# A change to a kernel

A Trainium2 kernel in raw Bass. Each change is traced through the code before it is run; then its result is given, and at the end why.

## The inputs

The reference program's inputs, by name, type and shape:

~~~text
L0_attn_hidden_states: float32 [8, 1024, 256]
L0_attn_norm_w: float32 [256]
L0_attn_norm_b: float32 [256]
L0_attn_in_proj_w: float32 [256, 1024]
L0_attn_conv_w: float32 [512, 4]
L0_attn_conv_b: float32 [512]
L0_attn_x_proj_w: float32 [512, 96]
L0_attn_dt_proj_w: float32 [64, 512]
L0_attn_dt_proj_b: float32 [512]
L0_attn_A_log: float32 [512, 16]
L0_attn_D_param: float32 [512]
L0_attn_out_proj_w: float32 [512, 256]
L0_ffn_w_gate: float32 [704, 256]
L0_ffn_w_up: float32 [704, 256]
L0_ffn_w_down: float32 [256, 704]
~~~

## The kernel

This version passes the check below. Parts that the changes do not touch are left out, as marked.

~~~python
from contextlib import ExitStack
import concourse.bass as bass
from concourse import mybir
ALU = mybir.AluOpType
ACT = mybir.ActivationFunctionType
AX_X = mybir.AxisListType.X
F32 = mybir.dt.float32
BF16 = mybir.dt.bfloat16
P = 128
EPS = 1e-5
QBLOCK = 16
BELOW_ONE = 1.0 - 2.0**-23
# ... lines 13 to 44 left out
CHUNKS = 4
# ... lines 46 to 52 left out
class MixerConstants:
    def __init__(self, a, D, DI, XP):
        KD = D // P
        self.w_in = a.sb("w_in", [P, KD, 2 * DI])
        self.w_x = a.sb("w_x", [P, CHUNKS, XP])
        self.w_dt = a.sb("w_dt", [RANK, DI])
        self.w_out = a.sb("w_out", [P, CHUNKS, D])
        self.cw = a.sb("conv_w", [P, CHUNKS, TAPS])
        self.cb = a.sb("conv_b", [P, CHUNKS])
        self.dtb = a.sb("dt_b", [P, CHUNKS])
        self.dpar = a.sb("d_param", [P, CHUNKS])
# ... lines 64 to 66 left out
        self.conv_diag = a.sb("conv_diag", [P, CHUNKS, TAPS, P])
        self.d_diag = a.sb("d_diag", [P, CHUNKS, P])
# ... lines 69 to 75 left out
        self.zeros = a.sb("zeros", [P, CHUNKS, TAPS - 1])
class Preparation:
    PARTS = ((0, 4), (4, 8), (8, 11))
    def __init__(self, nc, ctx, psum, ident, wgu, wd, wgu_out, wd_out, stored, const, weights, params, at):
# ... lines 80 to 83 left out
        F, D = self.w_gate.shape
# ... lines 85 to 119 left out
        self.mixer_loads = 16 * (6 + 3 * CHUNKS + 2 * (D // P))
# ... lines 121 to 159 left out
    def block_scales(self, dve, w):
        V = self.nc.vector
        m, s, r = self.amax[w], self.scale[w], self.recip[w]
        dve.wait_ge(self.loaded[w], 64 if w == 1 else 16)
        self.dve_then(dve, V.tensor_reduce(m[:, :], blocks(self.raw[w][:, :]), AX_X, ALU.max,
                                           apply_absolute_value=True))
        self.dve_then(dve, V.tensor_scalar(s[:, :], m[:, :], 1.0 / 6.0, 1e-12, ALU.mult, ALU.max))
        self.dve_then(dve, V.reciprocal(r[:, :], s[:, :]))
        V.tensor_scalar(r[:, :], r[:, :], BELOW_ONE, None, ALU.mult).then_inc(self.scales_done, 1)
    def to_grid(self, dve, w):
        V = self.nc.vector
        xs, k = self.xn[w][:, :], self.square[w][:, :]
        dve.wait_ge(self.squared, w + 1)
        self.dve_then(dve, V.scalar_tensor_tensor(xs, k, KNEE, xs, ALU.add, ALU.add))
        self.dve_then(dve, V.scalar_tensor_tensor(xs, k, KNEE, xs, ALU.add, ALU.subtract, reverse1=True))
        V.tensor_tensor(blocks(self.raw[w][:, :]), blocks(xs), spread(self.scale[w][:, :]), ALU.mult)\
# ... lines 176 to 199 left out
    def divide(self, pool, w):
        pool.wait_ge(self.scales_done, w + 1)
        self.nc.gpsimd.tensor_tensor(blocks(self.xn[w][:, :]), blocks(self.raw[w][:, :]), spread(self.recip[w][:, :]),
                                     ALU.mult).then_inc(self.divided, 1)
# ... lines 204 to 284 left out
    def keep_part(self, act, w):
        lo, hi = self.PARTS[w]
        for k in range(self.D // P):
            n = 2 * w + k
            act.wait_ge(self.turned, n + 1)
            self.nc.scalar.activation(self.wgu[:, k, lo * P:hi * P], self.psum[:, self.bank_of(n), 0:(hi - lo) * P],
                                      ACT.Copy).then_inc(self.kept, 1)
    def scalar(self, act, j, point):
# ... lines 293 to 310 left out
        elif at == (1, 0):
            two = self.ND * P
            for n in range(2):
                act.wait_ge(self.turned, 7 + n)
                A.activation(self.wd[:, 2 * n:2 * n + 2, :].rearrange("p k d -> p (k d)"),
                             self.psum[:, self.bank_of(6 + n), :], ACT.Copy).then_inc(self.kept, 1)
            act.wait_ge(self.turned, 9)
            last, L = self.bank_of(8), self.LASTK
            A.activation(self.wd[:, self.KD - 2, :], self.psum[:, last, 0:two], ACT.Copy)
            for half in range(2):
                ins = A.activation(self.wd[half * L:(half + 1) * L, self.KD - 1, :], self.psum[0:L, last, two:2 * two],
                                   ACT.Copy)
# ... lines 323 to 325 left out
        elif at == (2, 0):
            act.wait_ge(self.mixer_loaded, self.mixer_loads)
            A.activation(self.alog_nd[:, :].rearrange("g (n d) -> g n d", d=NCH),
                         self.alog[:, :].rearrange("g (d n) -> g n d", d=NCH), ACT.Copy).then_inc(self.alog_sorted, 1)
        elif at == (3, 1):
# ... lines 331 to 333 left out
            A.activation(const.aneg[:, :], const.aneg[:, :], ACT.Copy, scale=-1.0)
        elif point == 1 and 4 <= j < 4 + CHUNKS:
            c = j - 4
            act.wait_ge(self.ident_done, 1)
            A.activation(const.d_diag[:, c, :], self.ident[:, :], ACT.Copy, scale=const.dpar[:, c:c + 1])
            for t in range(TAPS):
                A.activation(const.conv_diag[:, c, t, :], self.ident[:, :], ACT.Copy, scale=const.cw[:, c, t:t + 1])
# ... lines 341 to 396 left out
def ffn(nc, ctx, psum, call, sig, src, dst, ident, wgu, wd,
        at, late_at=None, prep=None, stored=None, wgu_in=None, wd_in=None, dst_normed=None, const=None, ahead=None):
    T, D = src.shape[0] // (2 * P), src.shape[1]
# ... lines 400 to 446 left out
    V = nc.vector
# ... lines 448 to 491 left out
    def vector(dve, part):
        if part == FIRST:
            V.memset(eps[:, :], EPS)
            V.memset(minus[:, :], -1.0)
            V.memset(mhalf[:, :], -0.5).then_inc(sig.const_set, 1)
        def gated(t, j, i):
# ... lines 498 to 500 left out
            V.tensor_tensor(h[:, j % 2, t * F:(t + 1) * F], sg[:, t, :], psG[:, F:2 * F], ALU.mult)\
             .then_inc(sig.h_done, 1)
        def result(t, j, i):
# ... lines 504 to 508 left out
            V.scalar_tensor_tensor(y[:, (j - 2) % 4, t, :], psD[t], 0.5, x[:, (j - 2) % 8, t, :],
                                   ALU.mult, ALU.add).then_inc(sig.y_done, 1)
        def step(j, i):
            X1, X2, S, H, L, Y = (on(j, i, off) for off in (1, 2, 4, 0, -1, -2))
# ... lines 513 to 517 left out
            if S:
# ... lines 519 to 521 left out
                for t in range(2):
                    ins = V.bn_stats(stats[:, t, :], x[:, (j + 4) % 8, t, :])
                ins.then_inc(sig.stats_done, 1)
            if X1:
                dve.wait_ge(sig.xk_done, i + 2)
                if S:
# ... lines 528 to 530 left out
                V.scalar_tensor_tensor(xt[:, :], xk[:, :], KNEE, xt[:, :], ALU.add, ALU.add).then_inc(sig.xmagic_done, 1)
            if S:
# ... lines 533 to 536 left out
                for t in range(2):
                    ins = V.bn_aggr(mv[:, j % 2, t, :], stats[:, t, :])
                ins.then_inc(sig.mv_done, 1)
            if X1:
                dve.wait_ge(sig.xmagic_done, i + 2)
                V.scalar_tensor_tensor(xt[:, :], xk[:, :], KNEE, xt[:, :], ALU.add, ALU.subtract, reverse1=True)\
# ... lines 543 to 546 left out
                V.tensor_tensor(blocks(xq[:, (j + 1) % 2, :]), blocks(xt[:, :]), spread(xs[:, (j + 1) % 2, :]),
                                ALU.mult).then_inc(sig.xq_done, 1)
            if prep is not None:
                prep.vector(dve, j, 1)
            if L:
                dve.wait_ge(sig.hk_done, i)
                V.scalar_tensor_tensor(hn[:, l2, :], hk[:, :], KNEE, hn[:, l2, :], ALU.add, ALU.add)\
                 .then_inc(sig.hmagic_done, 1)
                dve.wait_ge(sig.hmagic_done, i)
                V.scalar_tensor_tensor(hn[:, l2, :], hk[:, :], KNEE, hn[:, l2, :], ALU.add, ALU.subtract, reverse1=True)\
# ... lines 557 to 559 left out
            if X2:
                dve.wait_ge(sig.xn_done, i + 3)
                V.tensor_reduce(xm[:, :], blocks(xn[:, s2, :]), AX_X, ALU.max,
                                apply_absolute_value=True).then_inc(sig.xm_done, 1)
                dve.wait_ge(sig.xm_done, i + 3)
                V.tensor_scalar(xs[:, s2, :], xm[:, :], 1.0 / 6.0, 1e-12, ALU.mult, ALU.max)\
                 .then_inc(sig.xs_done, 1)
                dve.wait_ge(sig.xs_done, i + 3)
                V.reciprocal(xr[:, :], xs[:, s2, :]).then_inc(sig.xrc_done, 1)
            if H:
                dve.wait_ge(sig.h_done, i * 2 + 2)
                V.tensor_reduce(hm[:, :], blocks(h[:, s2, :]), AX_X, ALU.max,
                                apply_absolute_value=True).then_inc(sig.hm_done, 1)
                dve.wait_ge(sig.hm_done, i + 1)
                V.tensor_scalar(hs[:, j % 4, :], hm[:, :], 1.0 / 6.0, 1e-12, ALU.mult, ALU.max)\
                 .then_inc(sig.hs_done, 1)
                dve.wait_ge(sig.hs_done, i + 1)
                V.reciprocal(hr[:, :], hs[:, j % 4, :]).then_inc(sig.hrc_done, 1)
            if X2:
# ... lines 579 to 581 left out
                V.tensor_tensor(blocks(xt[:, :]), blocks(xn[:, s2, :]), spread(xr[:, :]), ALU.mult)\
# ... lines 583 to 591 left out
            if A:
                for t in range(2):
                    ins = V.bn_aggr(ymv[:, t, :], ystats[:, t, :])
                ins.then_inc(sig.y_mv_done, 1)
            if Y and dst_normed is not None:
# ... lines 597 to 599 left out
                for t in range(2):
                    ins = V.bn_stats(ystats[:, t, :], y[:, (j - 2) % 4, t, :])
# ... lines 602 to 607 left out
    def gpsimd(pool, part):
        G = nc.gpsimd
        def step(j, i):
            if prep is not None:
                prep.gpsimd(pool, j)
            if on(j, i, 4):
# ... lines 614 to 621 left out
                G.tensor_tensor(f, m[:, :, 0], r, ALU.mult).then_inc(sig.mean_scaled, 1)
                pool.wait_ge(sig.mean_scaled, i + 5)
                G.tensor_tensor(f, f, minus[:, :], ALU.mult).then_inc(sig.shift_done, 1)
            if on(j, i, -1):
# ... lines 626 to 632 left out
                for lo, hi in ((0, LAST // QBLOCK), (LAST // QBLOCK, NH)):
                    to = hq[:, l2, 2 * lo * QBLOCK:2 * hi * QBLOCK]
                    ins = G.tensor_tensor(to.rearrange("p (t n b) -> p t n b", t=2, b=QBLOCK), of[:, :, lo:hi, :],
                                          by[:, :, lo:hi, :], ALU.mult)
                ins.then_inc(sig.hq_done, 1)
            if on(j, i, 0):
# ... lines 639 to 641 left out
                G.tensor_tensor(blocks(hn[:, j % 2, :]), blocks(h[:, j % 2, :]), spread(hr[:, :]),
                                ALU.mult).then_inc(sig.hn_done, 1)
            if dst_normed is not None and on(j, i, -3):
# ... lines 645 to 647 left out
                G.tensor_tensor(yvar[:, :], ymv[:, :, 1], const.one_eps[:, :], ALU.mult).then_inc(sig.y_var_scaled, 1)
# ... lines 649 to 653 left out
                G.tensor_tensor(yshift[:, :], ymv[:, :, 0], yrstd[:, :], ALU.mult).then_inc(sig.y_mean_scaled, 1)
                pool.wait_ge(sig.y_mean_scaled, i - 2)
                G.tensor_tensor(yshift[:, :], yshift[:, :], const.minus[:, :], ALU.mult).then_inc(sig.y_shift_done, 1)
# ... lines 657 to 664 left out
    def scalar(act, part):
        A = nc.scalar
        def keep_h(t, j, i):
# ... lines 668 to 671 left out
            A.activation(hT[:, t, 0:hi], psH[:, 0:hi], ACT.Copy).then_inc(sig.hT_kept, 1)
        def keep_x(t, j, i):
# ... lines 674 to 676 left out
            A.activation(xT[:, (j + 1) % 2, t * D:(t + 1) * D], psX[t], ACT.Copy).then_inc(sig.xT_kept, 1)
# ... lines 678 to 680 left out
        def step(j, i):
# ... lines 682 to 726 left out
            if on(j, i, 2):
                act.wait_ge(sig.xrc_done, i + 3)
                A.activation(xr[:, :], xr[:, :], ACT.Copy, scale=BELOW_ONE).then_inc(sig.xr_done, 1)
            if on(j, i, 0):
                act.wait_ge(sig.hrc_done, i + 1)
                A.activation(hr[:, :], hr[:, :], ACT.Copy, scale=BELOW_ONE).then_inc(sig.hr_done, 1)
# ... lines 733 to 836 left out
FIRST_JOBS = [("T", 0), ("P", 0), ("P", 1), ("T", 1), ("C", 0), ("C", 1), ("C", 2), ("C", 3), ("P", 2), ("P", 3),
              ("T", 2), ("X", 0), ("C", 4), ("C", 5), ("C", 6), ("C", 7), ("P", 4), ("P", 5), ("T", 3), ("X", 1),
              ("C", 8), ("C", 9), ("C", 10), ("C", 11), ("P", 6), ("P", 7), ("X", 2), ("C", 12), ("C", 13),
              ("C", 14), ("C", 15), None, ("X", 3), ("D", 0), ("D", 1), ("B", 0), ("B", 1), ("B", 2), ("B", 3), None]
FIRST_LOADS = {0: (0, 1), 5: (2,), 10: (3,)}
FIRST_SILU = {9: 0, 17: 1, 24: 2, 31: 3}
JOBS = [(0, "D", 2), (0, "D", 3), (1, "Z", 0), (2, "Z", 1), (4, "T", 0), (5, "P", 0), (6, "P", 1), (8, "O",
        0), (9, "C", 0), (10, "C", 1), (11, "C", 2), (12, "C", 3), (13, "T", 1), (13, "D", 4), (14, "P", 2),
        (15, "D", 5), (16, "P", 3), (17, "O", 1), (19, "C", 4), (20, "C", 5), (21, "X", 0), (22, "C", 6), (23,
        "C", 7), (24, "T", 2), (25, "Z", 2), (26, "Z", 3), (27, "O", 2), (28, "P", 4), (29, "P", 5), (30, "C",
        8), (31, "X", 1), (32, "D", 6), (32, "C", 9), (33, "D", 7), (34, "C", 10), (35, "C", 11), (36, "T",
        3), (36, "Z", 4), (37, "Z", 5), (38, "O", 3), (39, "P", 6), (40, "P", 7), (41, "X", 2), (42, "C", 12),
        (43, "C", 13), (44, "C", 14), (45, "C", 15), (47, "X", 3), (49, "D", 0), (49, "D", 1), (52, "B", 0),
        (52, "B", 1), (53, "B", 2), (53, "B", 3), (55, "Z", 6), (56, "Z", 7)]
PER_BATCH = {"T": 4, "P": 8, "C": 16, "X": 4, "B": 4, "D": 8, "Z": 8, "O": 4}
SILU_SLOTS = {13: 0, 26: 1, 37: 2, 45: 3}
LOAD_SLOTS = {0: (0, 1), 6: (2,), 15: (3,)}
LOG, ADD, SCALE = 2, 3, 4
CAST1, REST1, CAST2, CAST3 = 6, 7, 8, 9
SPREAD = 6
RES_SLOT = 50
SPREADS = 8
LATER = (0, 0, 0, 1)
STORE_SLOTS = {slot + 1: k for slot, kind, k in JOBS if kind == "O"}
GATE = 4
LAST_LOAD_SLOT = 48
LEAD = 2
QUAD = 6
def round_jobs(r, n_batches, full):
    out = []
    for slot, kind, k in JOBS:
        rel = {"O": -1, "Z": 0}.get(kind, 1)
        if kind == "D" and k >= 2:
            rel = 0
        if not full:
            b = r + rel
            if b < 0 or b >= n_batches:
                continue
        out.append((slot, kind, rel, k))
    return out
class Carried:
    def __init__(self, units, sync, sync_end, act, pool, pe):
        self.units = units
        self.sync, self.sync_end = sync, sync_end
        self.act, self.pool, self.pe = act, pool, pe
class Mixer:
    def __init__(self, first, last, run, first_end, early_end, late_at, late_end):
        self.first, self.last, self.run = first, last, run
        self.first_end, self.early_end, self.late_at, self.late_end = first_end, early_end, late_at, late_end
def mixer(nc, outer, psum, at, src, src_normed, dst, ident, B, const):
    N, D = src.shape
    L = N // B
    DI = CHUNKS * P
    XP = const.w_x.shape[2]
    KD = D // P
    SEL = 3 * 32
    a = Alloc(nc, outer, "mix_", at)
    def tiles(par):
        return (a.sb(f"u{par}", [P, CHUNKS, L]), a.sb(f"hnT{par}", [P, KD, L]), a.sb(f"xp{par}", [XP, L]),
                a.sb(f"bc{par}", [P, 2, L]))
    even = tiles(0)
    xin = a.sb("xin", [P, CHUNKS, TAPS - 1 + QT])
    xtok = a.sb("x_tokens", [P, 2, 2, D])
    delta = a.sb("delta", [P, L])
    du = a.sb("delta_u", [P, L])
    parts = a.sb("parts", [P, 3, L], BF16)
    early_end = a.at
    stack = a.sb("stack", [SEL, 2, 4, L], BF16)
    first_end = a.at
    u, hnT, xp, bc = zip(even, tiles(1))
    zs = a.sb("silu_z", [P, 2, L])
    late_at = a.at
    da = a.sb("decay", [P, SPREADS, L])
    w = a.sb("scan", [P, RING, L])
    late_end = a.at
    xres = a.sb("x_residual", [P, 4, 2, D])
    ps_job = [bank(psum, 0), bank(psum, 7)]
    ps_du, ps_y = psum[:, 1:5, :].rearrange("p (s h) b -> p s (h b)", s=2), bank(psum, 5, 2)
    delta_dram = nc.dram_tensor("delta_rows", [2, DI, L], F32, kind="Internal").ap()
    S = a.sem
    x_in = [S("x_in0"), S("x_in1")]
    made = {k: S("made_" + k) for k in "TPCXBDZO"}
    taken = {k: S("taken_" + k) for k in "TPCXBDZO"}
    hist = S("conv_history")
    silu_u = S("silu_u")
    log_done = S("log_done")
    exp_abs = S("exp_abs")
    delta_done = S("delta_done")
    du_done = S("du_done")
    cast1, rest1, cast2, cast3 = S("cast1_du"), S("rest1_du"), S("cast2_du"), S("cast3_du")
    stacked = [S(f"stacked_du{p}") for p in range(2)]
    delta_kept = S("delta_kept")
# ... lines 929 to 935 stand in the diff
            program(r, r, False)
    def slots(r):
        return range(58 if r == -1 else 0, 64)
    def job_list(r, full):
        before = []
        if r == -1:
            return []
        if r > 0:
            before = [(s, k, rel - 1, n) for s, k, rel, n in round_jobs(r - 1, B, False)]
        mine = round_jobs(r, B, full)
        both = before + mine
        start = len(before)
        assert start % 2 == 0
        return [(s, k, rel, n, (m % 2), both[start + m - 2][1:] if start + m >= 2 else None)
                for m, (s, k, rel, n) in enumerate(mine)]
    def nth(kind, b, n):
        return b * PER_BATCH[kind] + (n + 1)
    def core(r, full):
        return full or 0 <= r < B
    def ahead(r, R, slot, by):
        return (r, R, slot + by) if slot + by < 64 else (r + 1, R + 1, slot + by - 64)
    def chunk_turn(b, cc):
        return b * 2 + (cc // 2 if cc % 2 == 0 else (cc + 1) // 2)
    def chunk(b, c):
        return b * CHUNKS + (c + 1)
    def load_tokens(sy, b, q, first):
        if not first:
            sy.wait_ge(made["T"], b * 4 + (q - 1))
        sy.dma_start(xtok[:, q % 2, :, :],
                     src_normed[bass.ds(b * L + q * QT, QT), :].rearrange("(t p) d -> p t d", p=P))\
          .then_inc(x_in[q % 2], 16)
    def restack(sy, r, c, s):
        sy.wait_ge([cast1, cast2, cast3][s], chunk(r, c))
        for q in range(4):
            sy.dma_start(stack[32 * s:32 * s + 32, c % 2, q, :], parts[32 * q:32 * q + 32, s, :])\
              .then_inc(stacked[c % 2], 16)
    def keep_delta(sy, b, par, c):
        sy.wait_ge(delta_done, chunk(b, c))
        sy.dma_start(delta_dram[par, c * P:(c + 1) * P, :], delta[:, :]).then_inc(delta_kept, 16)
    def log_delta(act, n):
        act.wait_ge(taken["D"], n * 2)
        nc.scalar.activation(du[:, :], du[:, :], ACT.Exp, scale=-1.0).then_inc(exp_abs, 1)
        act.wait_ge(exp_abs, n)
        nc.scalar.activation(du[:, :], du[:, :], ACT.Ln, bias=1.0).then_inc(log_done, 1)
    def add_delta(pool, n):
        pool.wait_ge(log_done, n)
        nc.gpsimd.tensor_tensor(delta[:, :], delta[:, :], du[:, :], ALU.add).then_inc(delta_done, 1)
    def scale_u(pool, b, par, cc, n):
        pool.wait_ge(delta_done, n)
        pool.wait_ge(silu_u, b * 4 + 4)
        nc.gpsimd.tensor_tensor(du[:, :], delta[:, :], u[par][:, cc, :], ALU.mult).then_inc(du_done, 1)
    def part1(act, n, before):
        act.wait_ge(du_done, n)
        if before is not None:
            act.wait_ge(*before)
        nc.scalar.activation(parts[:, 0, :], du[:, :], ACT.Copy).then_inc(cast1, 1)
    def leave1(pool, n):
        pool.wait_ge(cast1, n)
        nc.gpsimd.tensor_tensor(du[:, :], du[:, :], parts[:, 0, :], ALU.subtract).then_inc(rest1, 1)
    def part2(act, n):
        act.wait_ge(rest1, n)
        nc.scalar.activation(parts[:, 1, :], du[:, :], ACT.Copy).then_inc(cast2, 1)
# ... lines 998 to 1003 stand in the diff
        nc.scalar.activation(v, v, ACT.Silu).then_inc(silu_u, 1)
    def make(pe, r, R, kind, rel, n, bank):
        b = R + rel
        par = (r + rel) % 2
        job = ps_job[bank]
        if kind == "T":
            pe.wait_ge(x_in[n % 2], 16 * (b * 2 + (n // 2 + 1)))
            for k in range(KD):
                for t in range(2):
                    ins = nc.tensor.transpose(job[:, (2 * k + t) * P:(2 * k + t + 1) * P],
                                              xtok[:, n % 2, t, k * P:(k + 1) * P], ident[:, :])
        elif kind == "P":
            q, h = divmod(n, 2)
            pe.wait_ge(taken["T"], b * 4 + (q + 1))
            for c in range(2):
                for k in range(KD):
                    ins = nc.tensor.matmul(job[:, c * QT:(c + 1) * QT],
                            const.w_in[:, k, (2 * h + c) * P:(2 * h + c + 1) * P],
                            hnT[par][:, k, q * QT:(q + 1) * QT], start=(k == 0), stop=(k == KD - 1))
        elif kind == "C":
            q, c = divmod(n, 4)
            pe.wait_ge(taken["P"], b * 8 + (2 * q + 2))
            for t in range(TAPS):
                ins = nc.tensor.matmul(job[:, 0:QT], const.conv_diag[:, c, t, :], xin[:, c, t:t + QT],
                        start=(t == 0), stop=(t == TAPS - 1))
        elif kind == "X":
            pe.wait_ge(silu_u, b * 4 + (n + 1))
            for c in range(CHUNKS):
                ins = nc.tensor.matmul(job[0:XP, 0:QT], const.w_x[:, c, :], u[par][:, c, n * QT:(n + 1) * QT],
                        start=(c == 0), stop=(c == CHUNKS - 1))
        elif kind == "B":
            which, h = divmod(n, 2)
            pe.wait_ge(taken["X"], b * 4 + 4)
            ins = nc.tensor.matmul(job, const.sel_bc[RANK:RANK + 2 * NST, which, :],
                    xp[par][RANK:RANK + 2 * NST, h * 512:(h + 1) * 512], start=True, stop=True)
        elif kind == "D":
            c, h = divmod(n, 2)
            pe.wait_ge(taken["X"], b * 4 + 4)
            ins = nc.tensor.matmul(job, const.w_dt[:, c * P:(c + 1) * P], xp[par][0:RANK, h * 512:(h + 1) * 512],
                    start=True, stop=True)
        elif kind == "Z":
            c, h = divmod(n, 2)
            pe.wait_ge(taken["T"], b * 4 + 4)
            for k in range(KD):
                ins = nc.tensor.matmul(job, const.w_in[:, k, DI + c * P:DI + (c + 1) * P],
                        hnT[par][:, k, h * 512:(h + 1) * 512], start=(k == 0), stop=(k == KD - 1))
        elif kind == "O":
            pe.wait_ge(yg_done, b * 4 + 4)
            pe.wait_ge(res_in[n], 16 * (b + 1))
            for t in range(2):
                for c in range(CHUNKS):
                    nc.tensor.matmul(job[:, t * D:(t + 1) * D], u[par][:, c, (2 * n + t) * P:(2 * n + t + 1) * P],
                      const.w_out[:, c, :], start=(c == 0), stop=False)
                ins = nc.tensor.matmul(job[:, t * D:(t + 1) * D], ident[:, :], xres[:, n, t, :], start=False, stop=True)
        ins.then_inc(made[kind], 1)
    def take(act, r, full, R, kind, rel, n, bank):
        b = R + rel
        par = (r + rel) % 2
        job = ps_job[bank]
        done = nth(kind, b, n)
        if kind != "Z":
            act.wait_ge(made[kind], done)
        if kind == "T":
            q = n
            if not (isinstance(b, int) and b < 2) and q == 0:
                act.wait_ge(made["Z"], (b - 1) * 8)
            for k in range(KD):
                ins = nc.scalar.activation(hnT[par][:, k, q * QT:(q + 1) * QT], job[:, k * QT:(k + 1) * QT],
                                   ACT.Identity, bias=const.nb[:, k:k + 1], scale=const.nw[:, k:k + 1])
            ins.then_inc(taken[kind], 1)
        elif kind == "P":
            q, h = divmod(n, 2)
            if h == 0 and q > 0:
                act.wait_ge(made["C"], b * 16 + 4 * q)
                nc.scalar.activation(xin[:, :, 0:TAPS - 1], xin[:, :, QT:QT + TAPS - 1], ACT.Copy).then_inc(hist, 1)
                act.wait_ge(hist, b * 3 + q)
            elif h == 0:
                if not (isinstance(b, int) and b == 0):
                    act.wait_ge(made["C"], b * 16)
                nc.scalar.activation(xin[:, :, 0:TAPS - 1], const.zeros[:, :, :], ACT.Copy)
            nc.scalar.activation(xin[:, 2 * h:2 * h + 2, TAPS - 1:], job.rearrange("p (c t) -> p c t", c=2),
                         ACT.Copy).then_inc(taken[kind], 1)
        elif kind == "C":
# ... lines 1087 to 1089 left out
            nc.scalar.activation(u[par][:, c, q * QT:(q + 1) * QT], job[:, 0:QT], ACT.Identity,
                         bias=const.cb[:, c:c + 1]).then_inc(taken[kind], 1)
        elif kind == "X":
            nc.scalar.activation(xp[par][:, n * QT:(n + 1) * QT], job[0:XP, 0:QT], ACT.Copy).then_inc(taken[kind], 1)
        elif kind == "B":
            which, h = divmod(n, 2)
            nc.scalar.activation(bc[par][:, which, h * 512:(h + 1) * 512], job, ACT.Copy).then_inc(taken[kind], 1)
        elif kind == "D":
            c, h = divmod(n, 2)
            if h == 0 and not (isinstance(b, int) and b * CHUNKS + c == 0):
                act.wait_ge(delta_kept, 16 * (b * CHUNKS + c))
                act.wait_ge(cast3, b * CHUNKS + c)
            nc.scalar.activation(delta[:, h * 512:(h + 1) * 512], job, ACT.Relu, bias=const.dtb[:, c:c + 1])
            nc.scalar.activation(du[:, h * 512:(h + 1) * 512], job, ACT.Abs, bias=const.dtb[:, c:c + 1])\
             .then_inc(taken[kind], 1)
        elif kind == "Z":
            c, h = divmod(n, 2)
            act.wait_ge(made[kind], done)
            if h == 0 and not (isinstance(b, int) and b * CHUNKS + c < 2):
                act.wait_ge(yg_done, b * CHUNKS + (c - 1))
            nc.scalar.activation(zs[:, c % 2, h * 512:(h + 1) * 512], job, ACT.Silu).then_inc(taken[kind], 1)
# ... lines 1111 to 1142 left out
    def first_pe(pe, k):
        if k < len(FIRST_JOBS) and FIRST_JOBS[k] is not None:
            kind, n = FIRST_JOBS[k]
            if k > 0:
                pk, pn = FIRST_JOBS[k - 1] or FIRST_JOBS[k - 2]
                pe.wait_ge(taken[pk], nth(pk, 0, pn))
            make(pe, -1, -1, kind, 1, n, 0)
    def last_sync(sy, k, normed_stored=None):
        if k == 5:
            for q in range(4):
                sy.wait_ge(out_stored[q], 16 * B)
    def last_pe(pe, k):
        if k < 2:
            pe.wait_ge(taken["Z"], B * PER_BATCH["Z"])
        elif k < 4:
            pe.wait_ge(taken["O"], nth("O", B - 1, k - 2))
        if k < 4:
            make(pe, B, B, "O", -1, k, k % 2)
        if k == 4:
            pe.wait_ge(taken["O"], B * PER_BATCH["O"])
    def last_act(act, k):
        if k < 4:
            take_output(act, B, k, k % 2)
            store_output(act, B, k)
    def nothing(eng, step=None):
        pass
    def take_output(act, R, n, bank):
        act.wait_ge(made["O"], nth("O", R - 1, n))
        nc.scalar.activation(xres[:, n, :, :], ps_job[bank].rearrange("p (t d) -> p t d", t=2),
                             ACT.Copy).then_inc(taken["O"], 1)
    def store_output(act, R, k):
        act.wait_ge(taken["O"], nth("O", R - 1, k))
        act.dma_start(dst[bass.ds((R - 1) * L + k * QT, QT), :].rearrange("(t p) d -> p t d", p=P),
                      xres[:, k, :, :]).then_inc(out_stored[k], 16)
    def run(block, after):
        @block.sync
        def _(sy):
            def spread_delta(r, R, slot):
                c, s = divmod(slot, SLOTS)
                n = R * 64 + (slot + 1)
                if s == 0:
                    sy.wait_ge(delta_kept, 16 * chunk(R, c))
                elif slot >= SPREADS or r > 0:
                    sy.wait_ge(scan_done, n - SPREADS + (1 if s == SLOTS - 1 else 0))
                row = c * P + 32 * (s % 4) + 8 * (s // 4)
                sy.dma_start(da[:, slot % SPREADS, :],
                             delta_dram[r % 2, row:row + NCH, :].unsqueeze(0).to_broadcast([NST, NCH, L]))\
                  .then_inc(spread_in[slot % SPREADS], 16)
            def program(r, R, full):
                for slot in slots(r):
                    if -1 < r < B - 1:
                        for q in LOAD_SLOTS.get(slot, ()):
                            load_tokens(sy, R + 1, q, False)
                    if r == B - 1 and slot == LAST_LOAD_SLOT:
                        sy.wait_ge(made["O"], nth("O", B - 2, 3))
                        for k in range(4):
                            sy.wait_ge(out_stored[k], 16 * 2)
                        after.sync(sy, FIRST)
                    c, s = divmod(slot, SLOTS)
                    if (c < 3 and core(r, full)) or (c == 3 and -1 < r < B - 1):
                        b, rb, cc = (R, r, c + 1) if c < 3 else (R + 1, r + 1, 0)
                        if s - LATER[c] == SCALE:
                            keep_delta(sy, b, rb % 2, cc)
                        for part, when in enumerate((CAST1, CAST2, CAST3)):
                            if s - LATER[c] == when:
                                restack(sy, b, cc, part)
                    rr, R2, at = ahead(r, R, slot, SPREAD)
                    if core(rr, full):
                        spread_delta(rr, R2, at)
            rounds(sy, program)
            for k in range(4):
                sy.wait_ge(out_stored[k], 16 * (B - 1))
            after.sync(sy, REST)
        @block.gpsimd
        def _(pool):
            G = nc.gpsimd
            def program(r, R, full):
                for slot in slots(r):
                    c, s = divmod(slot, SLOTS)
                    if core(r, full):
# ... lines 1223 to 1228 stand in the diff
                        n = chunk(b, cc)
                        if s - LATER[c] == ADD:
                            add_delta(pool, n)
                        if s - LATER[c] == SCALE:
                            scale_u(pool, b, par, cc, n)
                        if s - LATER[c] == REST1:
                            leave1(pool, n)
                        if s - LATER[c] == CAST3:
# ... lines 1237 to 1242 stand in the diff
            A = nc.scalar
            def load_residual(r, R, k):
                if r > 0:
                    act.wait_ge(out_stored[k], 16 * R)
                act.dma_start(xres[:, k, :, :],
                             src[bass.ds(R * L + k * QT, QT), :].rearrange("(t p) d -> p t d", p=P))\
                  .then_inc(res_in[k], 16)
            def program(r, R, full):
                jobs = job_list(r, full)
                for slot in slots(r):
                    c, s = divmod(slot, SLOTS)
                    for sl, kind, rel, n, bank, _ in jobs:
                        if sl == slot and kind not in "OZ":
                            take(act, r, full, R, kind, rel, n, bank)
                    rr, R2, at = ahead(r, R, slot, LEAD)
                    if core(rr, full):
                        act.wait_ge(spread_in[at % SPREADS], 16 * (R2 * (64 // SPREADS) + (at // SPREADS + 1)))
                        c2, s2 = divmod(at, SLOTS)
# ... lines 1261 to 1266 stand in the diff
                        load_residual(r, R, slot - RES_SLOT)
                    b, cc = (R, c + 1) if c < 3 else (R + 1, 0)
                    if (c < 3 and core(r, full)) or (c == 3 and -1 < r < B - 1):
                        n = chunk(b, cc)
                        if s - LATER[c] == LOG:
                            log_delta(act, n)
                        if s - LATER[c] == CAST1:
                            part1(act, n, (stacked[(cc + 1) % 2], 16 * 12 * chunk_turn(b, cc)))
                        if s - LATER[c] == CAST2:
                            part2(act, n)
                    if any(k == "Z" and sl == slot and n % 2 for sl, k, _, n, _, _ in jobs):
                        for sl, kind, rel, n, bank, _ in jobs:
                            if kind == "Z" and sl in (slot, slot - 1):
                                take(act, r, full, R, kind, rel, n, bank)
                    for sl, kind, rel, n, bank, _ in jobs:
                        if kind == "O" and sl == slot:
                            take_output(act, R, n, bank)
                    if -1 < r < B - 1 and slot in SILU_SLOTS:
# ... lines 1285 to 1298 stand in the diff
                dve.wait_ge(dbu_done, n)
                if slot >= 8 or r > 0:
                    dve.wait_ge(y_made, R * 16 + (slot - 8) // 4 + 1)
                V.tensor_tensor_scan(w[:, slot % RING, :], da[:, slot % SPREADS, :], ps_du[:, slot % 2, :], 0.0,
                                     ALU.mult, ALU.add).then_inc(scan_done, 1)
            def program(r, R, full):
                for slot in slots(r):
                    c, s = divmod(slot, SLOTS)
                    if core(r, full):
                        n = R * 64 + (slot + 1)
                        dve.wait_ge(rep_du, n)
                        if slot == 0:
# ... lines 1311 to 1323 stand in the diff
            M = nc.tensor.matmul
            def sum_quad(r, R, m, h):
# ... lines 1326 to 1332 stand in the diff
                    ins = M(y[32 * q:32 * q + 32, :], const.red[:, i, :, :].rearrange("p a b -> p (a b)"),
                            w[:, (4 * m + q) % RING, h * 512:(h + 1) * 512],
                            start=(i == 0), stop=False, skip_group_check=True)
                if i == 3:
                    ins = M(y, const.d_diag[:, c, :], u[r % 2][:, c, h * 512:(h + 1) * 512],
                            start=False, stop=True, skip_group_check=True)
                if h == 1:
                    ins.then_inc(y_made, 1)
            def replicate(r, R, slot):
                c, s = divmod(slot, SLOTS)
                i, q = divmod(s, 4)
                if s == 0:
                    pe.wait_ge(stacked[c % 2], 16 * 12 * (R * 2 + (c // 2 + 1)))
                if slot > 1 or r > 0:
                    pe.wait_ge(scan_done, R * 64 + (slot - 1))
                for h in range(2):
                    ins = M(ps_du[:, slot % 2, h * 512:(h + 1) * 512], const.sel[0:SEL, i, :],
                            stack[:, c % 2, q, h * 512:(h + 1) * 512], start=True, stop=True)
                ins.then_inc(rep_du, 1)
            def program(r, R, full):
                jobs = job_list(r, full)
                for slot in slots(r):
                    c, s = divmod(slot, SLOTS)
                    if slot == 0 and core(r, full):
                        replicate(r, R, 0)
                    if slot < 63 and core(r, full):
                        replicate(r, R, slot + 1)
                    for h in range(2):
                        m, late = divmod(slot - QUAD - h, 4)
                        if late == 0 and m >= 0 and core(r, full):
                            sum_quad(r, R, m, h)
                        if slot == QUAD + h - 4 and (full or r >= 1):
                            sum_quad(r - 1, R - 1, 15, h)
                    for sl, kind, rel, n, bank, prev in jobs:
                        if sl == slot:
                            if prev is not None:
                                pk, prel, pn = prev
                                pe.wait_ge(taken[pk], nth(pk, R + prel, pn))
                            make(pe, r, R, kind, rel, n, bank)
# ... lines 1372 to 1378 stand in the diff
    units.update({(32, 4): 40, (33, 1): 41, (33, 0): 42, (34, 0): 43, (35, 0): 44})
    first = Carried(units, first_sync, first_sync_end, first_act, first_pool, first_pe)
    last = Carried({(-1, 0): 0, (0, 1): 1, (0, 4): 2, (1, 1): 3, (2, 0): 4, (7, 0): 5},
                   last_sync, nothing, last_act, nothing, last_pe)
    return Mixer(first, last, run, first_end, early_end, late_at, late_end)
def macaron_kernel(nc, hidden, norm_w, norm_b, in_proj_w, conv_w, conv_b, x_proj_w, dt_proj_w, dt_proj_b,
                   A_log, D_param, out_proj_w, w_gate, w_up, w_down, out):
    B, L, D = hidden.shape
    F = w_gate.shape[0]
    tokens = hidden.rearrange("b l d -> (b l) d")
    result = out.rearrange("b l d -> (b l) d")
    after_ffn1 = nc.dram_tensor("after_ffn1", [B * L, D], F32, kind="Internal").ap()
    normed = nc.dram_tensor("normed_ffn1", [B * L, D], F32, kind="Internal").ap()
    after_mixer = nc.dram_tensor("after_mixer", [B * L, D], F32, kind="Internal").ap()
    with ExitStack() as ctx:
        a = Alloc(nc, ctx, "")
        ident = a.sb("ident", [P, P])
        const = MixerConstants(Alloc(nc, ctx, "mix_"), D, conv_w.shape[0], x_proj_w.shape[1])
        sig = FfnSignals(Alloc(nc, ctx, "ffn_"))
        shapes = [P, D // P, 2 * F], [P, -(-F // P), D]
        wgu_fp4 = nc.dram_tensor("w_gate_up_fp4", shapes[0], F32, kind="Internal").ap()
        wd_fp4 = nc.dram_tensor("w_down_fp4", shapes[1], F32, kind="Internal").ap()
        base = -(-nc.sbuf_base // 32) * 32
        psum = a.ps("all", [P, 8, 512])
        mix = mixer(nc, ctx, psum, base, after_ffn1, normed, after_mixer, ident, B, const)
        stored = sig.weights_stored
        with ExitStack() as of_ffn1:
            block = of_ffn1.enter_context(nc.Block())
            b = Alloc(nc, of_ffn1, "ffn1_", mix.first_end)
            wgu, wd = b.sb("w_gate_up", shapes[0]), b.sb("w_down", shapes[1])
            params = dict(norm_w=norm_w, norm_b=norm_b, in_proj_w=in_proj_w, conv_w=conv_w, conv_b=conv_b,
                          x_proj_w=x_proj_w, dt_proj_w=dt_proj_w, dt_proj_b=dt_proj_b, A_log=A_log, D_param=D_param,
                          out_proj_w=out_proj_w)
            prep = Preparation(nc, of_ffn1, psum, ident, wgu, wd, wgu_fp4, wd_fp4, stored, const,
                               (w_gate, w_up, w_down), params, base)
            assert prep.end <= mix.first_end
            one, _ = ffn(nc, of_ffn1, psum, 0, sig, tokens, after_ffn1, ident, wgu, wd, b.at, prep=prep,
                         stored=stored, dst_normed=normed, const=const, ahead=mix.first)
            @block.sync
            def _(sp):
                one.sync(sp, FIRST)
                one.sync(sp, REST)
            @block.vector
            def _(dve):
                one.vector(dve, FIRST)
                one.vector(dve, REST)
            @block.gpsimd
            def _(pool):
                one.gpsimd(pool, FIRST)
                one.gpsimd(pool, REST)
            @block.scalar
            def _(act):
                one.scalar(act, FIRST)
                one.scalar(act, REST)
            @block.tensor
            def _(pe):
                one.tensor(pe, FIRST)
                one.tensor(pe, REST)
        b = Alloc(nc, ctx, "ffn2_", base)
        wgu, wd = b.sb("w_gate_up", shapes[0]), b.sb("w_down", shapes[1])
        two, two_end = ffn(nc, ctx, psum, 1, sig, after_mixer, result, ident, wgu, wd, b.at, late_at=mix.late_at,
                           wgu_in=wgu_fp4, wd_in=wd_fp4, ahead=mix.last)
        assert two_end <= mix.late_end
        with nc.Block() as block:
            mix.run(block, two)
_INS = ["L0_attn_hidden_states", "L0_attn_norm_w", "L0_attn_norm_b", "L0_attn_in_proj_w", "L0_attn_conv_w",
        "L0_attn_conv_b", "L0_attn_x_proj_w", "L0_attn_dt_proj_w", "L0_attn_dt_proj_b", "L0_attn_A_log",
        "L0_attn_D_param", "L0_attn_out_proj_w", "L0_ffn_w_gate", "L0_ffn_w_up", "L0_ffn_w_down"]
def kernel(**inputs):
    import numpy as _np
    import concourse.bacc as _bacc
    from concourse import mybir as _mybir
    from concourse.bass_utils import run_bass_kernel_spmd as _run
    nc = _bacc.Bacc("TRN2", target_bir_lowering=False, num_devices=1,
                     dynamic_dma_scratch_size=1024)
    arrays, args = {}, []
    for name in _INS:
        a = _np.ascontiguousarray(inputs[name])
        arrays[f"in_{name}_dram"] = a
        args.append(nc.dram_tensor(f"in_{name}_dram", a.shape, _mybir.dt.from_np(a.dtype), kind="ExternalInput").ap())
# ... lines 1459 to 1463 left out
~~~

## The check

Each version is built for the chip and then run in the instruction-level simulator with its race detector on. The run must end, and the outputs must be finite and agree with the reference within bounds. A version can fail by a data race, a semaphore race, a deadlock, NaN or inf, wrong values, a read of memory that it has not written, or a refusal by the build. The simulator fills memory that was never written with NaN and refuses most reads of bytes that still belong to an earlier tile. The race detector takes semaphore waits and drains, with what follows from them, as order. Queue order serves between TensorE's matmuls and transposes, except in the row-tile case below; on another engine it does not order a compute instruction's write after an earlier compute instruction's read, whatever the distance. It also counts as data races, when nothing orders them, two engines on one PSUM bank and 32-partition quadrant, reads included; two matmuls from different row tiles of one tiling mode into one bank and quadrant; and two Pool instructions in which different Q7 cores both read or both write the same 16 partitions, the cores being counted from each operand's start partition. A wait on an engine's compute instruction covers its earlier compute instructions. Most reads of SBUF or PSUM bytes last written under another tensor's name are refused, padding included.

## Change 1, to the kernel above

~~~diff
--- before.py
+++ after.py
@@ -929,7 +929,7 @@
     spread_in = [S(f"delta_spread{k}") for k in range(SPREADS)]
     rep_du = S("rep_du")
     exp_done, dbu_done, scan_done, hc_done = S("exp_done"), S("dbu_done"), S("scan_done"), S("hc_done")
-    y_made, yg_done = S("y_made"), S("gate_done")
+    y_made, y_taken, yg_done = S("y_made"), S("y_taken"), S("gate_done")
     res_in, out_stored = [S(f"res_in{k}") for k in range(4)], [S(f"out_stored{k}") for k in range(4)]
     def rounds(eng, program):
         for r in range(-1, B):
@@ -998,6 +998,13 @@
     def part3(pool, n):
         pool.wait_ge(cast2, n)
         nc.gpsimd.tensor_tensor(parts[:, 2, :], du[:, :], parts[:, 1, :], ALU.subtract).then_inc(cast3, 1)
+    def take_y(act, b, c):
+        act.wait_ge(y_made, chunk(b, c) * 4)
+        nc.scalar.activation(u[b % 2][:, c, :], ps_y[:, :], ACT.Copy).then_inc(y_taken, 1)
+    def gate(pool, b, c):
+        pool.wait_ge(y_taken, chunk(b, c))
+        pool.wait_ge(taken["Z"], chunk(b, c) * 2)
+        nc.gpsimd.tensor_tensor(u[b % 2][:, c, :], u[b % 2][:, c, :], zs[:, c % 2, :], ALU.mult).then_inc(yg_done, 1)
     def silu_quarter(act, b, par, q):
         act.wait_ge(taken["C"], b * 16 + 4 * (q + 1))
         v = u[par][:, :, q * QT:(q + 1) * QT]
@@ -1223,6 +1230,8 @@
                         pool.wait_ge(scan_done, R * 64 + (slot + 1))
                         wt = w[:, slot % RING, :]
                         G.tensor_tensor(wt, wt, bc[r % 2][:, 1, :], ALU.mult).then_inc(hc_done, 1)
+                    if s == GATE and (c > 0 or r >= 1) and core(r, full):
+                        gate(pool, *((R, c - 1) if c > 0 else (R - 1, 3)))
                     b, cc = (R, c + 1) if c < 3 else (R + 1, 0)
                     par = (r if c < 3 else r + 1) % 2
                     if (c < 3 and core(r, full)) or (c == 3 and -1 < r < B - 1):
@@ -1237,6 +1246,7 @@
                             part3(pool, n)
             rounds(pool, program)
             after.gpsimd(pool, FIRST)
+            gate(pool, B - 1, CHUNKS - 1)
             after.gpsimd(pool, REST)
         @block.scalar
         def _(act):
@@ -1261,6 +1271,8 @@
                         qi = 16 * c2 + 4 * (s2 % 4) + s2 // 4
                         A.activation(da[:, at % SPREADS, :], da[:, at % SPREADS, :], ACT.Exp,
                                      scale=const.aneg[:, qi:qi + 1]).then_inc(exp_done, 1)
+                    if s == GATE and (c > 0 or r >= 1) and core(r, full):
+                        take_y(act, *((R, c - 1) if c > 0 else (R - 1, 3)))
                     if r >= 1 and slot in STORE_SLOTS:
                         store_output(act, R, STORE_SLOTS[slot])
                     if core(r, full) and RES_SLOT <= slot < RES_SLOT + 4:
@@ -1285,14 +1297,11 @@
                         silu_quarter(act, R + 1, (r + 1) % 2, SILU_SLOTS[slot])
             rounds(act, program)
             after.scalar(act, FIRST)
+            take_y(act, B - 1, CHUNKS - 1)
             after.scalar(act, REST)
         @block.vector
         def _(dve):
             V = nc.vector
-            def gate(b, c):
-                dve.wait_ge(y_made, chunk(b, c) * 4)
-                dve.wait_ge(taken["Z"], chunk(b, c) * 2)
-                V.tensor_tensor(u[b % 2][:, c, :], ps_y[:, :], zs[:, c % 2, :], ALU.mult).then_inc(yg_done, 1)
             def scan(r, R, slot):
                 n = R * 64 + (slot + 1)
                 dve.wait_ge(exp_done, n)
@@ -1311,13 +1320,10 @@
                             dve.wait_ge(taken["B"], (R + 1) * 4)
                         V.tensor_tensor(ps_du[:, slot % 2, :], ps_du[:, slot % 2, :], bc[r % 2][:, 0, :], ALU.mult)\
                          .then_inc(dbu_done, 1)
-                    if s == GATE and (c > 0 or r >= 1) and core(r, full):
-                        gate(*((R, c - 1) if c > 0 else (R - 1, 3)))
                     if core(r, full):
                         scan(r, R, slot)
             rounds(dve, program)
             after.vector(dve, FIRST)
-            gate(B - 1, CHUNKS - 1)
             after.vector(dve, REST)
         @block.tensor
         def _(pe):
@@ -1326,7 +1332,7 @@
                 c, i = divmod(m, 4)
                 y = ps_y[:, h * 512:(h + 1) * 512]
                 if i == 0 and h == 0 and (m > 0 or r > 0):
-                    pe.wait_ge(yg_done, R * 4 + c)
+                    pe.wait_ge(y_taken, R * 4 + c)
                 if h == 0:
                     pe.wait_ge(hc_done, R * 64 + 4 * (m + 1))
                 for q in range(4):
@@ -1372,7 +1378,7 @@
             rounds(pe, program)
             for h in range(2):
                 sum_quad(B - 1, B - 1, 15, h)
-            pe.wait_ge(yg_done, B * CHUNKS)
+            pe.wait_ge(y_taken, B * CHUNKS)
             after.tensor(pe, FIRST)
             after.tensor(pe, REST)
     units = {(AHEAD + k // PLACES, k % PLACES): k for k in range(len(FIRST_JOBS))}
~~~

### Trace

**Step 1. Hunks.**
- Hunk 1 adds semaphore `y_taken`.
- Hunk 2 adds `take_y`: ACT reads PSUM banks 5 and 6 (`ps_y`), writes `u[b % 2][:, c, :]` and increments `y_taken`. It also adds `gate`: Pool multiplies `u` in place by `zs[:, c % 2, :]` and increments `yg_done`.
- Hunk 3 puts `gate` in the Pool program at s == 4, after the hc multiply.
- Hunk 4 puts the last Pool gate between `FIRST` and `REST`.
- Hunk 5 puts `take_y` in the ACT program at s == 4, after the exp.
- Hunk 6 adds the last `take_y` on ACT and removes the DVE `gate` with its waits on `y_made` and `taken["Z"]`.
- Hunk 7 removes the DVE calls.
- Hunk 8 makes `sum_quad` wait on `y_taken`. Hunk 9 does the same for the tail wait on PE.

**Step 2. Operand legality.** Does Pool touch PSUM now? `gate` names `u` and `zs`, both from `a.sb`, so it does not; the Trainium skill's PSUM page forbids GpSimd any PSUM operand. ACT reads 1024 fp32 per partition from two banks, under that engine's 4K free-dimension limit for PSUM. The output is fp32 SBUF of shape [128, 1024], which equals `u[..][:, c, :]`. Legal.

**Step 3. First trip, batch 0 chunk 0.** `sum_quad` runs at slots 6+4m+h, so m=3 h=1 falls at slot 19 and raises `y_made` to 4. `take_y(0, 0)` at slot 20 waits for `chunk(0,0) * 4` = 4. That increment sits on the `d_diag` matmul, the last reader of `u[0][:, 0, :]` for chunk 0. The ACT overwrite of `u` therefore follows both that read and the final write of banks 5 and 6. Pool waits for `y_taken` 1 and `taken["Z"]` 2; Z 0 and Z 1 are taken at slot 2. PE begins m=4 at slot 22 and waits for `y_taken` 0*4+1 = 1. ACT has then finished reading the banks, so no collision remains.

**Step 4. Other readers of u chunk c.** Could ACT overwrite `u` while Pool still reads it in `scale_u`? `scale_u` increments `du_done`, and `part1` on ACT waits `du_done` n at s == 6 of the preceding chunk, well before `take_y` of the same chunk. The X matmuls read all chunks of `u`, but they are earlier PE instructions than the quad whose `y_made` is awaited. The silu writes are earlier on ACT, yet queue order is not needed: `silu_u` goes to PE's X matmuls and returns through `y_made`. Covered.

**Step 5. In-place gate and its consumers.** `pool.wait_ge(y_taken, chunk(b, c))` orders the ACT write before Pool's read. Each Q7 core reads and writes its own 16 partitions. `O` waits `yg_done` b*4+4, so w_out reads gated data. The reuse of `u` by kind C of a later batch is guarded in lines 1087 to 1089, left out; the diff leaves them unchanged, and a wait on `made["O"]` would imply Pool's gate through `yg_done`.

**Step 6. zs reuse.** For c=2, `take` Z waits `yg_done` b*4+1, which now signals that Pool has read `zs[0]` for chunk 0. For c=0 of batch 1 the wait is 4-1 = 3, gate (0,2), issued at slot 52 of round 0. For c=1 it is 4, gate (0,3), at slot 4 of round 1. The counter follows the new reader, so the write-after-read order holds.

**Step 7. Deadlock in a middle trip, slot 20.** Pool blocks in `gate` until ACT's `take_y`. ACT at slot 20 first takes C 5, then issues the exp for slot 22, then waits `y_made` 4. PE needs `hc_done` 16 for m=3, which Pool gives at slot 15. PE reaches slot 20 with replicate 21, needing `scan_done` 20. Scan 19 needs `exp_done` 20 (ACT slot 18) and `y_made` (19-8)//4+1 = 3. Nothing there needs Pool past slot 19. Pool's `scale_u` at slot 20 comes after the gate, and its consumer `part1` is at ACT slot 22, after `take_y`. No cycle.

**Step 8. Round boundary.** In round 1 at slot 4 ACT waits `y_made` 16. PE runs m=15 of round 0 at slots 2 and 3, before its slot 4 work. Replicate 4 at PE slot 3 needs scan 2 of that round, whose exp was issued at ACT slot 0. Scan slot 2 waits `y_made` 16+(-2)+1 = 15, already reached from m=14. PE at slot 6 waits `y_taken` 4. `O` 0 at slot 8 waits `yg_done` 4, given by Pool at slot 4. It closes.

**Step 9. Waits lost on DVE.** Does DVE still have order for the `w` ring? `scan` carries its own `dve.wait_ge(y_made, ...)`, so ring reuse is independent of the removed gate. `ps_du` is ordered by `rep_du` and `scan_done`. The read of `bc` has its own `taken["B"]` wait.

**Step 10. Early weight loads at slot 48 of the last round.** `made["O"]` of batch B-2 formerly implied DVE progress through `yg_done`. Now it implies Pool's gate, then `y_taken`, `y_made`, `hc_done` and Pool's wait on `scan_done`, which covers every DVE read of that batch's `bc`. Same coverage.

**Step 11. Tail.** ACT runs `FIRST`, then `take_y` with `y_made` 4*chunk(B-1,3), from PE's quads before its tail wait. PE waits `y_taken` B*4, then starts ffn2 `FIRST`. `last_pe` 0 needs `yg_done`, which Pool gives after its own `FIRST`. A cycle would need ACT or Pool `FIRST` to depend on PE `FIRST`. The split of steps is left out (lines 602 to 607 and 657 to 664), so this is not decided by printed code. The old placement required DVE's `FIRST` to be free of PE, and nothing printed makes the other engines differ.

**Step 12. DVE REST without the final y_made wait.** Could it write an ffn2 tile lying over `w`, `da` or `zs` while PE reads `w` or Pool reads `zs`? `h` is written after gate/up matmuls, which come after PE's tail wait. `xm` and `xs` follow `xn_done`, whose producer is not printed. Tile placement is also left out. No printed pair of accesses is shown unordered; some risk stays.

**Step 13. Weighing.** No fault is shown. The riskiest new access is ACT's overwrite of `u[b % 2][:, c, :]`, which `act.wait_ge(y_made, chunk(b, c) * 4)` closes; next is Pool's read, closed by the `y_taken` wait. What remains is the unprinted tail, first as a race and then as a deadlock. The forecast is a pass.

Verdict before the run: it passes the check (chance of passing: 74 in 100).

### Result

The version deadlocked.

~~~text
DeadlockException: Deadlock detected!
simulate(): machine quiescent with 6 timeline(s) still parked — deadlock:
  Core 0: PE waits for ACT, ACT waits for PE.
  The program has branches, so an instruction said to be still to come may never run.
  Core 0: PE is stuck at I-22257 (EventSemaphore, just before kernel.py:1062): mix_y_taken (Sem204) is 31 and must be >= 32. ACT I-12088 (Activation, kernel.py:1003) would add 1, but comes 8 instructions after I-12074, where ACT is stuck.
  Core 0: ACT is stuck at I-12074 (Activation, kernel.py:1178): mix_made_O (Sem168) is 28 and must be >= 29. PE I-22268 (Matmult, kernel.py:1064) would add 1, but comes 11 instructions after I-22257, where PE is stuck; 3 more instructions would add to it.
  Core 0: SP is stuck at I-7318 (DMACopy, kernel.py:467): ffn_y_done (Sem144) is 64 and must be >= 66. DVE I-16188 (TensorScalarPtr, kernel.py:509) would add 1, but comes 66 instructions after I-16075, where DVE is stuck; 47 more instructions would add to it.
  Core 0: DVE is stuck at I-16075 (EventSemaphore, just before kernel.py:582): ffn_xr_done (Sem121) is 33 and must be >= 34. ACT I-12086 (Activation, kernel.py:729) would add 1, but comes 7 instructions after I-12074, where ACT is stuck; 22 more instructions would add to it.
  Core 0: PL is stuck at I-9008 (EventSemaphore, just before kernel.py:1007): mix_y_taken (Sem204) is 31 and must be >= 32. ACT I-12088 (Activation, kernel.py:1003) would add 1, but comes 8 instructions after I-12074, where ACT is stuck.
~~~

## Trying a fix

PE waits for `mix_y_taken` 32 (`B * CHUNKS`) and sees 31; Pool's last `gate` awaits the same count. ACT would add it in `take_y(act, B - 1, CHUNKS - 1)`, but is 8 instructions short, at `mix_made_O` 29 inside `after.scalar(act, FIRST)`. That count is `nth("O", 7, 0)` = 7*4+1, awaited by `last_act` 0 through `take_output`. `last_pe` 0 makes it only inside PE's `after.tensor(pe, FIRST)`, behind the `y_taken` wait. Hunk 6 therefore closes the cycle by placing the new read after ACT's `FIRST`; DVE and SP are parked behind it. Step 11 left this undecided. The last `take_y` must precede ACT's first carried job. Moving PE's wait behind its `FIRST` instead would not break the cycle: `last_pe` 0 needs `yg_done`, which Pool gives only after the same `y_taken`. Pool already reached its `gate`, so its placement stays.

~~~diff
--- before.py
+++ after.py
@@ -1297,6 +1297,6 @@
                         silu_quarter(act, R + 1, (r + 1) % 2, SILU_SLOTS[slot])
             rounds(act, program)
+            take_y(act, B - 1, CHUNKS - 1)
             after.scalar(act, FIRST)
-            take_y(act, B - 1, CHUNKS - 1)
             after.scalar(act, REST)
         @block.vector
~~~

`take_y` then needs only `y_made` 128, which PE's two tail `sum_quad` calls give before the `y_taken` wait, from Pool's `hc_done` 512. PE and Pool go on, `yg_done` reaches 32, and O 0 raises `made["O"]` to 29. ACT's `FIRST` now follows the last reads of `w`, so DVE work fed by it does too. DVE `REST` work not fed by it, and Pool's read of `zs` against ffn2 tiles of unprinted placement, could still race; that risk looks modest. Chance of passing: 84 in 100.

The patched version passed the check.

The run confirms that the last `take_y` placed before ACT's `FIRST` breaks the cycle; the patched version was not run on a chip. The patch cures the fault and keeps the move off DVE. It gives up any overlap of ACT's early `FIRST` work with PE's last quads. A `take_y` at the head of `last_act` for k == 0 might keep that overlap, untested.

## Why change 1 failed

The rule that decides the case comes from the code and the message: each queue blocks at its own unmet wait, so an increment behind such a wait cannot release the engine that would satisfy it. In the passing kernel PE's tail wait was on `yg_done` from DVE, whose `FIRST` finished without that output. The hang page of the Trainium skill names unsatisfiable waits as a cause of hangs, so a chip would hang too (not run).

The trace in hindsight. Step 11 went wrong. It named the right pair of calls, then set the suspicion aside with "nothing printed makes the other engines differ". The printed code does show a difference. `Carried` has `act`, `pool` and `pe` members but none for DVE. `last` passes `last_act` and `last_pe`, with `nothing` for Pool, and puts unit 0 at the early place `(-1, 0)`. Moving the drain from DVE to ACT could therefore move it behind a job that needs PE's own `FIRST`. The exact split is unprinted, but this should have ranked deadlock first.

Step 11 also stopped at `last_pe` 0 needing `yg_done`, without following ACT's wait back to PE. Step 13 ranked a race above the deadlock. The race suspected in step 12 was not shown: the patched version still has no DVE wait for the final `y_made` count between `rounds` and `REST`, and it passed, though DVE work fed by ACT's `FIRST` now follows ACT's wait.

The slot arithmetic of steps 3, 6 and 8 recounts correctly. Step 7 has one slip: with `LEAD` = 2 the exp that brings `exp_done` to 20, for slot 19, is issued at ACT slot 17, not 18. It is earlier than the trace says, so the step's conclusion stands. Step 4 has another: for chunk 0 of a later batch `LATER[3]` = 1 puts `part1` at s == 7, not 6, of the preceding chunk. That is still well before `take_y` of chunk 0, so the order holds.

To carry over. When a tail drain moves to another engine, list what that engine runs before it, carried work included. Check that none of it waits, directly or through another engine, for work that stands behind the wait for the drain.
